# A change to a kernel

A Trainium2 kernel in Tile. Each change is traced through the code before it is run; then its result is given, and at the end why.

## The inputs

The reference program's inputs, by name, type and shape:

~~~text
x: float32 [2708, 256]
adj: float32 [2708, 2708]
L0_gnn_W: float32 [256, 256]
L0_gnn_B: float32 [256]
L0_ffn_Wg: float32 [256, 8]
L0_ffn_bg: float32 [8]
L0_ffn_W1: float32 [8, 256, 1024]
L0_ffn_b1: float32 [8, 1024]
L0_ffn_W2: float32 [8, 1024, 256]
L0_ffn_b2: float32 [8, 256]
L1_gnn_W: float32 [256, 256]
L1_gnn_b: float32 [256]
L1_ffn_W1: float32 [256, 1024]
L1_ffn_b1: float32 [1024]
L1_ffn_Wg: float32 [1024, 8]
L1_ffn_bg: float32 [8]
L1_ffn_Wd: float32 [8, 1024, 256]
L1_ffn_bd: float32 [8, 256]
L2_gnn_W: float32 [256, 256]
L2_gnn_attn_src: float32 [1, 256]
L2_gnn_attn_dst: float32 [1, 256]
L2_ffn_Wr: float32 [256, 8]
L2_ffn_br: float32 [8]
L2_ffn_W1: float32 [8, 256, 512]
L2_ffn_b1: float32 [8, 512]
L2_ffn_W2: float32 [8, 512, 256]
L2_ffn_b2: float32 [8, 256]
L2_ffn_gamma: float32 [256]
L2_ffn_beta: float32 [256]
L3_gnn_W: float32 [256, 256]
L3_gnn_a_l: float32 [4, 64]
L3_gnn_a_r: float32 [4, 64]
L3_ffn_weight: float32 [256, 256]
L3_ffn_bias: float32 [256]
~~~

## The kernel

This version passes the check below. Parts that the changes do not touch are left out, as marked.

~~~python
from contextlib import ExitStack
import concourse.bass as bass
import concourse.tile as tile
from concourse import mybir
from concourse.masks import make_identity
from concourse._compat import with_exitstack
F32 = mybir.dt.float32
U8 = mybir.dt.uint8
I32 = mybir.dt.int32
AF = mybir.ActivationFunctionType
ALU = mybir.AluOpType
AX = mybir.AxisListType
P = 128
N = 2708
# ... lines 15 to 17 left out
NT = (N + P - 1) // P
W = 512
Q = P // 4
FULL, LAST = N // P, N % P
SKIP = Q - LAST
assert 0 < LAST <= Q and FULL == NT - 1
GROUPS = [range(0, 9), range(9, 16), range(16, NT)]
GROUPS1 = [range(0, 8), range(8, 16), range(16, NT)]
GMAX = max(len(q) for q in GROUPS)
CHUNKS = [(c, min(W, N - c)) for c in range(0, N, W)]
EPS = 1e-5
BIG = 1e30
def rows(t):
    return min(P, N - t * P)
# ... lines 32 to 34 left out
def load_tiles(nc, dst, tiles, src, first=0):
    done = []
    full = [t for t in tiles if rows(t) == P]
    if full:
        t0, m = full[0], len(full)
        done.append(nc.sync.dma_start(
            dst[:, t0 - first : t0 - first + m, :],
            src[t0 * P : (t0 + m) * P, :].rearrange("(t p) d -> p t d", p=P)))
    for t in tiles:
        if rows(t) < P:
            done.append(nc.sync.dma_start(dst[: rows(t), t - first, :],
# ... lines 46 to 48 left out
def adj_ffn4(ctx: ExitStack, tc: tile.TileContext, a: dict, out: bass.AP):
    nc = tc.nc
    v, s, g, te = nc.vector, nc.scalar, nc.gpsimd, nc.tensor
    const = ctx.enter_context(tc.tile_pool(name="const", reuse_waits="tile", bufs=1))
# ... lines 53 to 69 left out
    ident = const.tile([P, P], F32, name="ident")
    make_identity(nc, ident)
# ... lines 72 to 79 left out
    fold = const.tile([P, Q], F32, name="fold")
    v.tensor_reduce(fold[:, :, None], ident.rearrange("p (q z) -> p z q", z=Q), AX.X, ALU.add)
# ... lines 82 to 97 left out
    def pin(last=None):
        pinned.append(tc.keep_in_program_order(
# ... lines 100 to 119 left out
    def stats(tiles, src=None, by_log=False):
        G = len(tiles)
# ... lines 122 to 135 left out
    def norm_to(dst, t, i, st):
        v.tensor_scalar(dst, x[: rows(t), t, :], st[0][: rows(t), i, 0:1],
                        st[1][: rows(t), i : i + 1], op0=ALU.subtract, op1=ALU.mult)
    shifts = []
    def shift(st, G):
        nb = small.tile([P, G], F32, name="nb", tag=f"nb{G}", bufs=2)
        i = v.scalar_tensor_tensor(nb, st[0][:, :, 0], -1.0, st[1], op0=ALU.mult, op1=ALU.mult)
        shifts.append(i.ins.name)
        return nb
    def turn_to(xT, xn, r, bank=None):
        p = ps_tmp() if bank is None else bank
        for c in range(DC):
            te.transpose(p[:, c * P : c * P + r], xn[:, c * P : (c + 1) * P], ident[:r, :r])
# ... lines 149 to 167 left out
    def norm_stretch(xT, c0, w, by_log=False):
        own = tiles_of(c0, w)
        st = stats([t for t, _, _ in own], by_log=by_log)
        nb = shift(st, len(own)) if by_log else None
        for i, (t, k, r) in enumerate(own):
            xn = work.tile([P, D], F32, name="xn")[:r]
            if by_log:
                s.activation(xn, x[:r, t, :], AF.Identity, scale=st[1][:r, i : i + 1],
                             bias=nb[:r, i : i + 1])
            else:
                norm_to(xn, t, i, st)
            turn_to(xT[:, :, k : k + r], xn, r)
        return own
    def times(xT, k, r, w_sb, n, bank=None):
        p = ps_tmp() if bank is None else bank
        for c in range(DC):
            te.matmul(p[:r, :n], lhsT=xT[:, c, k : k + r], rhs=w_sb[:, c, :n],
                      start=(c == 0), stop=(c == DC - 1))
        return p[:r, :n]
    def score_columns(wa, n0, vec, nh, col):
        dk = D // nh
        for c in range(DC):
            o = work.tile([P, D], F32, name="o")
            v.tensor_tensor(o, wa[:, c, :n0], vec, ALU.mult)
            v.tensor_reduce(wa[:, c, col : col + nh], o.rearrange("p (h d) -> p h d", h=nh),
                            AX.X, ALU.add)
    def last_sums(p, cols, values, n):
        for j in range(NT):
            r, z = rows(j), j % 4 * Q
            te.matmul(p[z : z + Q, :n], lhsT=cols[:r, j, :], rhs=values(j, r), start=(j < 4),
                      stop=(j >= NT - 4), tile_position=(0, z))
        o = work.tile([P, D + 1], F32, name="last", bufs=1)
        s.copy(o[:, :n], p[:, :n])
        p = ps_tmp()
        te.matmul(p[:LAST, :n], lhsT=fold[:, SKIP:], rhs=o[:, :n], start=True, stop=True)
        return p[:LAST, :n]
    def spread_out(values):
        n = values.shape[1]
        p = ps_tmp()
        for z in range(0, P, Q):
            te.matmul(p[z : z + Q, :n], lhsT=ident[:LAST, :Q], rhs=values[:LAST, :], start=True,
                      stop=True, tile_position=(0, z))
        s.copy(values, p[:, :n])
    def last_rows(dst, parts):
        g.memset(dst, 1.0)
        for q, k, c0, w in parts:
            nc.sync.dma_start(dst[q * Q : q * Q + LAST, k : k + w],
                              a["adjT"][FULL * P :, c0 : c0 + w])
    def last_product(p, q, weights, k, values, stop=True):
        te.matmul(p, lhsT=weights[q * Q : q * Q + LAST, k : k + P],
                  rhs=values[q * Q : q * Q + LAST, : p.shape[1]], start=False, stop=stop,
                  tile_position=(q * Q, 0))
    def by_turns(own):
        return [(n, t, k) for z in range(2) for n, (t, k, _) in enumerate(own) if n % 2 == z]
    def last_columns(dst):
        v.memset(dst[:, FULL, :], 1.0)
        nc.sync.dma_start(dst[:, :FULL, :], a["adjT"][: FULL * P, N - Q :].rearrange(
            "(t p) c -> p t c", p=P))
        nc.sync.dma_start(dst[:LAST, FULL, :], a["adjT"][FULL * P :, N - Q :])
    def first_max(gt, vals, nt):
        mx = gt.tile([P, nt, 1], F32, name="g_mx", tag=f"g_mx{nt}")
        v.tensor_reduce(mx, vals, AX.X, ALU.max)
        c = gt.tile([P, nt, E], F32, name="g_c", tag=f"g_c{nt}")
        v.tensor_tensor(c, vals, mx.to_broadcast([P, nt, E]), ALU.is_ge)
        v.tensor_tensor(c, c, rev.to_broadcast([P, nt, E]), ALU.mult)
        cm = gt.tile([P, nt, 1], F32, name="g_cm", tag=f"g_cm{nt}")
        v.tensor_reduce(cm, c, AX.X, ALU.max)
        oh = gt.tile([P, nt, E], F32, name="g_oh", tag=f"g_oh{nt}")
        v.tensor_tensor(oh, c, cm.to_broadcast([P, nt, E]), ALU.is_equal)
        return oh, mx
    def softmax8(gt, vals, nt):
        mx = gt.tile([P, nt, 1], F32, name="s_mx", tag=f"s_mx{nt}")
        v.tensor_reduce(mx, vals, AX.X, ALU.max)
        e = gt.tile([P, nt, E], F32, name="s_e", tag=f"s_e{nt}")
        v.tensor_tensor(e, vals, mx.to_broadcast([P, nt, E]), ALU.subtract)
        lnexp(e, e, AF.Exp)
        sm = gt.tile([P, nt, 1], F32, name="s_sm", tag=f"s_sm{nt}")
        v.tensor_reduce(sm, e, AX.X, ALU.add)
        v.reciprocal(sm, sm)
        v.tensor_tensor(e, e, sm.to_broadcast([P, nt, E]), ALU.mult)
        return e
    def top2_weights(gt, vals, nt):
        oh1, v1 = first_max(gt, vals, nt)
        rest = gt.tile([P, nt, E], F32, name="g_rest", tag=f"g_rest{nt}")
        v.scalar_tensor_tensor(rest, oh1, -BIG, vals, op0=ALU.mult, op1=ALU.add)
        oh2, v2 = first_max(gt, rest, nt)
        e2 = gt.tile([P, nt, 1], F32, name="g_e2", tag=f"g_e2{nt}")
        v.tensor_tensor(e2, v2, v1, ALU.subtract)
        lnexp(e2, e2, AF.Exp)
        w1 = gt.tile([P, nt, 1], F32, name="g_w1", tag=f"g_w1{nt}")
        v.tensor_scalar(w1, e2, 1.0, None, op0=ALU.add)
        v.reciprocal(w1, w1)
        v.tensor_tensor(e2, e2, w1, ALU.mult)
        return (oh1, w1), (oh2, e2)
    def hidden(hT, xnT, w1, b1, c0, w, HC):
        for f in range(HC):
            p = ps_tmp()
            for c in range(DC):
                te.matmul(p[:, :w], lhsT=w1[:, c, f * P : (f + 1) * P], rhs=xnT[:, c, c0 : c0 + w],
                          start=(c == 0), stop=(c == DC - 1))
            i = s.activation(hT[:, f, :w], p[:, :w], AF.Gelu, bias=b1(f))
        return i
    def running(dst, vec, first):
        v.tensor_tensor_scan(dst, all_ones[:, :E], vec, first, ALU.mult, ALU.add)
    def route(pool, hot, G, first_row, last_rows, known):
        m = pool.tile([P, G + 1, E], F32, name="r_m")
        v.memset(m[:, G, :], 0.0)
        if len(hot) > 1:
            v.tensor_tensor(m[:, :G, :], hot[0], hot[1], ALU.add)
        else:
            v.tensor_copy(m[:, :G, :], hot[0])
        if last_rows < P:
            v.tensor_tensor(m[:, G - 1, :], m[:, G - 1, :], tail_ok.to_broadcast([P, E]), ALU.mult)
# ... lines 281 to 294 left out
        known.append((None, total))
        at = pool.tile([P, G, len(hot)], F32, name="r_at")
        for k, oh in enumerate(hot):
            to = pool.tile([P, G, E], F32, name="r_to")
            v.tensor_tensor(to, oh, pos, ALU.mult)
            v.tensor_reduce(at[:, :, k : k + 1], to, AX.X, ALU.add)
        ix = pool.tile([P, G, len(hot)], I32, name="r_ix")
        v.tensor_copy(ix, at)
        return ix
    def blocks(pool, brief, known, NB, B, name, done=None, full=False):
        M = B // P
        most = (N + B - 1) // B
# ... lines 307 to 310 left out
        for i, (start, held) in enumerate(known[:-1]):
            if was is None:
                v.tensor_tensor(vec[:, 1, :], start, held, ALU.subtract)
# ... lines 314 to 316 left out
            v.tensor_tensor(move, start, held, ALU.subtract)
            v.tensor_tensor(vec[:, 2 * i + 1, :], move, was, ALU.subtract)
            v.tensor_copy(vec[:, 2 * i, :], held)
# ... lines 320 to 326 left out
        v.tensor_tensor(c, rest[:, :, None].to_broadcast([P, E, most]),
                        steps[B, full][:, None, :most].to_broadcast([P, E, most]), ALU.is_gt)
# ... lines 329 to 375 left out
    def scatter(dst, ix, src, bound, group):
        i = g.indirect_dma_start(out=dst, out_offset=bass.IndirectOffsetOnAxis(ap=ix, axis=0),
# ... lines 378 to 381 left out
        scattered.setdefault(group, []).append(i.ins)
# ... lines 383 to 386 left out
    def gather(dst, src, ix, bound, group, past):
        i = g.indirect_dma_start(out=dst, out_offset=None, in_=src,
# ... lines 389 to 394 left out
    def expert_of(item):
        return nc.values_load(item[0][0][0:1, item[1] : item[1] + 1], engines=[mybir.EngineType.SP],
                              min_val=0, max_val=E - 1,
                              skip_runtime_bounds_check_because="at most E - 1 by a minimum")
    class Blocks:
        def __init__(self, pool, given, weights):
            self.pool, self.given = pool, given
            self.weights, self.ahead, self.rows, self.at = weights, [], [], [0, 0]
            self.late = None
            self.ik, self.ok = "taken0", "given0"
        def fetch(self, item):
            self.ahead.append(self.weights(self.at[0], expert_of(item)))
            self.at[0] += 1
        def fetch_rows(self, item):
            (_, ix, _), b, past, src, full = item
            pool, bufs = (self.pool, 2) if self.at[1] % 5 < 2 else (self.late, 3)
            self.at[1] += 1
# ... lines 412 to 416 left out
            self.rows.append(xs)
        def turn(self, pool, xs, after=None):
            xT = pool.tile([P, DC, 2 * P], F32, name="xTs", bufs=2)
            p = pools["psum"].tile([P, W], F32, name="turned", bufs=1)
            for k in range(2):
                for c in range(DC):
                    i = te.transpose(p[:, (c * 2 + k) * P : (c * 2 + k + 1) * P],
                                     xs[:, k, c * P : (c + 1) * P], ident)
# ... lines 425 to 472 left out
    class Units(Blocks):
# ... lines 474 to 481 left out
        def fetch_names(self, item):
# ... lines 483 to 486 left out
            self.named.append((m, src.shape[0]))
        def fetch_rows(self):
# ... lines 489 to 494 left out
            self.rows.append((m, h))
        def turn(self, pool, h):
            hT = pool.tile([P, HC, P], F32, name="hTs", bufs=3)
            for f in range(0, HC, 4):
                p = ps_acc()
                for i in range(4):
                    te.transpose(p[:, i * P : (i + 1) * P], h[:, (f + i) * P : (f + i + 1) * P], ident)
# ... lines 502 to 555 left out
    before = const.tile([P, P], F32, name="before")
    v.memset(before, 1.0)
    g.affine_select(before, before, pattern=[[1, P]], compare_op=ALU.is_gt, fill=0.0, base=0,
# ... lines 559 to 566 left out
    taken = [tc.dram_tile([2 * N, XW], F32, name="taken0"), tc.dram_tile([N, 2], F32, name="taken1")]
    given = [tc.dram_tile([2 * N, D], F32, name="given0"), tc.dram_tile([N, D], F32, name="given1")]
# ... lines 569 to 572 left out
    held = sum(rows(t) for q in GROUPS[:-1] for t in q)
    NA, MOST = 9, (2 * N - E) // (2 * P) + E
    assert NA <= -(-(2 * held - E * (2 * P - 1)) // (2 * P))
    ALWAYS = 15
    with ExitStack() as l0:
        hw = l0.enter_context(tc.tile_pool(name="h0", side="right", reuse_waits="tile", bufs=1))
# ... lines 579 to 592 left out
        gp = gnn.enter_context(tc.tile_pool(name="g0", reuse_waits="tile", bufs=3))
# ... lines 594 to 602 left out
        def send(tiles):
            G = len(tiles)
# ... lines 605 to 614 left out
            for i, t in enumerate(tiles):
# ... lines 616 to 624 left out
                gated.append(made.ins.name)
# ... lines 626 to 631 left out
            for i, t in enumerate(tiles):
                r = rows(t)
                for k in range(2):
                    scatter(taken[0], ix[:r, i, k : k + 1], xr[:r, i, k, :], 2 * N - 1, "taken0")
# ... lines 636 to 664 left out
        for tiles in GROUPS:
            end = tiles is GROUPS[-1]
            own = [(t, (t - tiles[0]) * P, P) for t in tiles if t < FULL]
# ... lines 668 to 672 left out
            for j in range(FULL):
                r = rows(j)
                ad = gp.tile([P, GMAX * P], F32, name="adrow", bufs=5)[:r, :w]
                i = nc.sync.dma_start(ad, a["adjT"][j * P : j * P + r, c0 : c0 + w])
                reads.append(i.ins.name)
                if begin and j % 2 == 0:
                    for t0 in (j,) if j < FULL - 3 else (j, j + 2) if j == FULL - 3 else ():
                        front(t0)
                if begin and j == FULL - 2:
                    spread_out(msg[:, FULL, :])
                if j == (FULL - 2 if begin else 12):
                    cols = [gp.tile([P, GMAX * P], F32, name=name, tag=name, bufs=bufs)[
                        :, : (1 + max(k for _, k in places.values())) * P]
                            for name, bufs in (("adrow", 5), ("y", 3), ("wt", 4))]
                    last_rows(cols[0], [(places[n][0], places[n][1] * P, c0 + n * P,
                                         min(2, len(own) - n) * P) for n in range(0, len(own), 2)])
                    weigh(*cols, P)
                    for n, t, _ in by_turns(own):
                        last_product(acc[n // 2][:, n % 2, :], places[n][0], cols[2],
                                     places[n][1] * P, msg[:, FULL, :], False)
# ... lines 693 to 695 left out
                for p, pair in zip(acc, pairs):
                    for n in pair:
# ... lines 698 to 700 left out
                        te.matmul(p[:q, n - pair[0], :], lhsT=wt[:, k : k + q],
                                  rhs=msg[:r, j, :], start=(j == 0 and n == pair[0]),
                                  stop=(j == FULL - 1 and n == pair[-1]))
                if end and j == 2:
                    cols = [gp.tile([P, GMAX * P], F32, name=name, tag=name, bufs=bufs)[
                        :, : NT * Q].rearrange("p (t c) -> p t c", c=Q)
                            for name, bufs in (("adrow", 5), ("y", 3), ("wt", 4))]
                    last_columns(cols[0])
                    weigh(*cols, P)
                    last = last_sums(acc[-1].rearrange("p k d -> p (k d)"), cols[2],
                                     lambda j, r: msg[:r, j, :], D)
                    v.tensor_tensor(x[:LAST, FULL, :], x[:LAST, FULL, :], last, ALU.add)
                if end and j == NT - 5:
                    past = list(scattered["taken0"])
                    items = [(full, b, past, taken[0][: 2 * held], True) for b in range(NA)]
# ... lines 716 to 719 left out
            for p, pair in zip(acc, pairs):
                if pair[0] == len(own):
                    continue
                t, m, q = own[pair[0]][0], len(pair), own[pair[-1]][2]
                v.tensor_tensor(x[:q, t : t + m, :], x[:q, t : t + m, :], p[:q, :m, :], ALU.add)
            if end:
# ... lines 726 to 729 left out
                    tc.tile_pool(name="c0", side="right", reuse_waits="tile", bufs=1))
                hcs.append(hc)
                own_rows.append(behind_gate.enter_context(
# ... lines 733 to 743 left out
        cs = hp.tile([P, N], F32, name="cs")
        left, read = [], []
        halves = [(j, c0) for j in range(NT) for c0 in (0, N // 2)]
# ... lines 747 to 749 left out
        def beside(b):
            if b == NA + 3:
                left.append(blocks_left(rest[2], MOST))
            while read:
                j, c0, ad = read.pop(0)
                r, sums = rows(j), cs[:, c0 : c0 + N // 2]
# ... lines 756 to 759 left out
            while halves and len(read) < (3 if b < NA else 2):
                j, c0 = halves.pop(0)
                ad = hp.tile([P, N // 2], F32, name="adhalf", bufs=3)
                behind_outputs(nc.sync.dma_start(
                    ad[: rows(j)], a["adjT"][j * P : j * P + rows(j), c0 : c0 + N // 2]))
                read.append((j, c0, ad))
# ... lines 766 to 768 left out
        for q, t0, t1 in ((P, 0, FULL), (LAST, FULL, NT)):
# ... lines 770 to 777 left out
    mp = ctx.enter_context(tc.tile_pool(name="mask", reuse_waits="tile", bufs=1))
    mask = mp.tile([P, NT, N], U8, name="mask")
    diag = mp.tile([P, NT, P], U8, name="diag")
    known = [(None, none)]
    held = sum(rows(t) for q in GROUPS1[:-1] for t in q)
    NA, MOST = 9, (N - E) // P + E + 1
    assert NA <= -(-(held - E * (P - 1)) // P)
    ALWAYS = 15
    with ExitStack() as l1:
# ... lines 787 to 798 left out
        gp = gnn.enter_context(tc.tile_pool(name="g1", reuse_waits="tile", bufs=2))
        wg = gt.tile([P, HC, Q], F32, name="wg", bufs=1)
# ... lines 801 to 806 left out
        def both(tiles):
            for t0 in tiles[::2]:
# ... lines 809 to 812 left out
                for some, r in ([(two, P)] if rows(two[-1]) == P else
                                [(two[:-1], P), (two[-1:], rows(two[-1]))]):
                    if not some:
                        continue
                    xs = x[:r, some[0] : some[-1] + 1, :]
                    for k in range(2):
                        i = v.tensor_tensor(xs, xs, o[:r, some[0] - t0 : some[-1] + 1 - t0,
# ... lines 820 to 825 left out
        def send1(tiles):
            G = len(tiles)
# ... lines 828 to 832 left out
            for i0 in range(0, G, 2):
# ... lines 834 to 843 left out
                for f in range(HC):
                    q = f % 4 * Q
                    te.matmul(p[q : q + Q, :w], lhsT=wg[:, f, :], rhs=hT[:, f, :w],
                              start=(f < 4), stop=(f >= HC - 4), tile_position=(0, q))
# ... lines 848 to 850 left out
                for i, k, r in own:
                    o = p[:r, (i - i0) * E : (i - i0 + 1) * E]
                    te.matmul(o, lhsT=lT[:, k : k + r], rhs=fold[:, :E], start=True, stop=True)
                    v.tensor_tensor(lg[:r, i, :], o, bg[:r], ALU.add)
                for i, k, r in own:
                    t, h = tiles[i], gt.tile([P, HC * P], F32, name="hrow", bufs=2)
                    for f in range(0, HC, 4):
                        p = ps_tmp()
                        for z in range(4):
                            te.transpose(p[:r, z * P : (z + 1) * P], hT[:, f + z, k : k + r], ident)
                        v.tensor_copy(h[:r, f * P : (f + 4) * P], p[:r, :])
                    g.dma_start(hid[t * P : t * P + r, :], h[:r])
            pin()
            probs = softmax8(gt, lg, G)
            sel, best = first_max(gt, probs, G)
            g.tensor_copy(names[:, :, 0:1].bitcast(I32), choice1[:, t0 : t0 + G, :])
            v.tensor_copy(names[:, :, 1:2], best)
            ix = route(gt, (sel,), G, t0 * P, rows(tiles[-1]), known)
            for i, t in enumerate(tiles):
                r = rows(t)
                scatter(taken[1], ix[:r, i, :], names[:r, i, :], N - 1, "taken1")
        psum_pool(sums, 4, 0)
        gsum = sums.enter_context(
            tc.tile_pool(name="gsum", reuse_waits="tile", bufs=1, space=bass.MemoryType.PSUM))
        norm_project(gp, w_l1,
                     lambda t, r, p: s.activation(sup[:r, t, :], p, AF.Copy,
                                                  scale=deg[:r, t : t + 1]), both, True)
        hid = tc.dram_tile([N, HC * P], F32, name="hid")
        work1 = Units(hw, given[1], weights1, hid)
        for tiles in GROUPS1:
            end = tiles is GROUPS1[-1]
            own = [(t, (t - tiles[0]) * P, P) for t in tiles if t < FULL]
            c0, w = tiles[0] * P, own[-1][1] + P
            pairs = banks(tiles)
            acc = [gsum.tile([P, 2, D], F32, name="acc2", bufs=4) for _ in pairs]
            def grow(p, t, m, q):
                o = work.tile([P, 2, D], F32, name="o2", bufs=2)[:q, :m, :]
                v.tensor_tensor(o, p, deg[:q, t : t + m, None].to_broadcast([q, m, D]), ALU.mult)
                v.tensor_tensor(o, o, b_l1[:q, None, :].to_broadcast([q, m, D]), ALU.add)
                v.scalar_tensor_tensor(x[:q, t : t + m, :], o, 0.0, x[:q, t : t + m, :],
                                       op0=ALU.max, op1=ALU.add)
            for j in range(NT):
                r = rows(j)
                if j == FULL:
                    r = P
                    if tiles is GROUPS1[0]:
                        spread_out(sup[:, FULL, :])
                ad = gp.tile([P, 8 * P], F32, name="adrow", tag="adrow", bufs=4)[:r, :w]
                if j < FULL:
                    nc.sync.dma_start(ad, a["adjT"][j * P : j * P + r, c0 : c0 + w])
                else:
                    last_rows(ad, [(q, 0, c0, w) for q in range(P // Q)])
                v.tensor_scalar(mask[:r, j, c0 : c0 + w], ad, 0.0, None, op0=ALU.is_gt)
                for t, k, q in own:
                    if t == j:
                        v.tensor_tensor(ad[:, k : k + r], ad[:, k : k + r], ident[:r, :r], ALU.add)
                        v.tensor_scalar(diag[:r, j, :r], ad[:, k : k + r], 0.0, None, op0=ALU.is_gt)
                if end and j == NT - 5:
                    past = list(scattered["taken1"])
                    work1.begin([(full, b, past, taken[1][:held], True) for b in range(NA)])
                if end and j == 2:
                    cols = gp.tile([P, 8 * P], F32, name="adlast", tag="adrow", bufs=4)[
                        :, : NT * Q].rearrange("p (t c) -> p t c", c=Q)
                    last_columns(cols)
                    v.tensor_scalar(mask[:, :FULL, FULL * P :], cols[:, :FULL, SKIP:], 0.0, None,
                                    op0=ALU.is_gt)
                    own_cols = cols[:LAST, FULL, SKIP:]
                    v.tensor_scalar(mask[:LAST, FULL, FULL * P :], own_cols, 0.0, None, op0=ALU.is_gt)
                    v.tensor_tensor(own_cols, own_cols, ident[:LAST, :LAST], ALU.add)
                    v.tensor_scalar(diag[:LAST, FULL, :LAST], own_cols, 0.0, None, op0=ALU.is_gt)
                    last = last_sums(acc[-1].rearrange("p k d -> p (k d)"), cols,
                                     lambda j, r: sup[:r, j, :], D)
                    grow(last[:, None, :], FULL, 1, LAST)
                if j == FULL:
                    for n, t, k in by_turns(own):
                        last_product(acc[n // 2][:, n % 2, :], n // 2, ad, k, sup[:, FULL, :],
                                     n == pairs[n // 2][-1])
                    continue
                for p, pair in zip(acc, pairs):
                    for n in pair:
                        if n == len(own):
                            continue
                        _, k, q = own[n]
                        te.matmul(p[:q, n - pair[0], :], lhsT=ad[:, k : k + q],
                                  rhs=sup[:r, j, :], start=(j == 0 and n == pair[0]), stop=False)
            for p, pair in zip(acc, pairs):
                if pair[0] < len(own):
                    t, m = own[pair[0]][0], len(pair)
                    grow(p[:, :m, :], t, m, P)
            if end:
                sums.close()
                gnn.close()
                psum_pool(l1, 3, 3)
                wbs["pool"] = l1.enter_context(
                    tc.tile_pool(name="w1", side="right", reuse_waits="tile", bufs=1))
                hc = l1.enter_context(
                    tc.tile_pool(name="c1", side="right", reuse_waits="tile", bufs=1))
                work1.more()
            send1(tiles)
            if tiles is GROUPS1[-2]:
                full = blocks(hw, gt, known, NA, P, "A", full=True)
        rest = blocks(hw, gt, known, MOST - NA, P, "B", done=full[2])
        gate.close()
        past = list(scattered["taken1"])
        items = [(rest, b, past, taken[1], False) for b in range(ALWAYS)]
        more = [(rest, b, past, taken[1], False) for b in range(ALWAYS, MOST - NA)]
        left = []
        def beside(b):
            if b == NA + 4:
                left.append(blocks_left(rest[2], MOST))
                as_bc = row_bc(work, "L2_gnn_attn_src", D, "elu_e")
                ad_bc = row_bc(work, "L2_gnn_attn_dst", D, "elu_e")
                g.dma_start(w_l2[:, :, :D], a["L2_gnn_WT"].rearrange("(c p) n -> p c n", p=P))
                score_columns(w_l2, D, as_bc, 1, D)
                score_columns(w_l2, D, ad_bc, 1, D + 1)
        work1.run(hc, items, beside)
        work1.run_rest(hc, more, left[0], ALWAYS)
    def elu_add(o, t, q):
        e = work.tile([P, D], F32, name="elu_e")[:q]
        v.tensor_scalar(e, o, 0.0, None, op0=ALU.min)
        lnexp(e, e, AF.Exp)
        v.scalar_tensor_tensor(x[:q, t, :], o, 0.0, x[:q, t, :], op0=ALU.max, op1=ALU.add)
        v.scalar_tensor_tensor(x[:q, t, :], e, -1.0, x[:q, t, :], op0=ALU.add, op1=ALU.add)
    def row_scores(kept, scores, t0, n):
        p = ps_tmp()
        te.transpose(p[:n, :P], scores, ident)
# ... lines 977 to 979 left out
    def row_factor(dst, kept, h, t0, n):
        nc.sync.dma_start(dst.rearrange("p (t c) -> p t c", c=P), kept[t0 : t0 + n, h : h + 1, :]
                          .rearrange("t h c -> h t c").to_broadcast([P, n, P]))
        lnexp(dst, dst, AF.Exp, scale=0.8)
    NH, DK, WIDE = 4, D // 4, 2 * W
    with tc.tile_pool(name="t3", reuse_waits="tile", bufs=1) as t3:
        arena = t3.tile([P, DC * N], F32, name="arena")
# ... lines 987 to 1009 left out
        with tc.tile_pool(name="g2", reuse_waits="tile", bufs=1) as gp:
            hh = gp.tile([P, NT, D + 1], F32, name="hh")
            G = gp.tile([P, NT, 1], F32, name="G")
# ... lines 1013 to 1015 left out
            for tiles in FOURS:
# ... lines 1017 to 1031 left out
                for i, (t, k, r) in enumerate(own):
                    ps.append(times(xT, k, r, w_l2, D + 2, ps_acc()))
# ... lines 1034 to 1041 left out
            spread_out(hh[:, FULL, :])
            spread_out(G[:, FULL, :])
# ... lines 1044 to 1061 left out
            def turned(t, q, summed=None):
# ... lines 1063 to 1068 left out
                for c in range(DC):
                    te.transpose(p[:, c * P : c * P + q], xn[:, c * P : (c + 1) * P], ident[:q, :q])
                    dst, src = xnT[:, c, t * P : t * P + q], p[:, c * P : c * P + q]
                    if summed is None:
                        s.copy(dst, src)
                    else:
                        s.activation(dst, src, AF.Copy, accum_out=xsum[:, c, summed : summed + 1])
# ... lines 1076 to 1081 left out
            v.tensor_scalar(wr, wr, 1.0 / N, None, op0=ALU.mult)
            t0, seen, todo = 0, 0, []
            for n in (5, 5, 5, 4, 2):
# ... lines 1085 to 1088 left out
                for j in range(NT):
                    r = P
                    e = gp.tile([P, 5 * P], F32, name="e", bufs=4)
                    v.scalar_tensor_tensor(e[:r, :w], Rb[:r, c0 : c0 + w], G[:r, j, :],
                                           mask[:r, j, c0 : c0 + w], op0=ALU.max, op1=ALU.mult)
                    for n, ((t, k, q), p) in enumerate(zip(own, acc)):
                        if j == FULL:
                            last_product(p[:, : D + 1], n % 4, e, k, hh[:, FULL, :])
# ... lines 1097 to 1102 left out
                if c0 == 0:
                    score_columns(wa, D, row_bc(work, "L3_gnn_a_r", D, "elu_e"), NH, D)
                    score_columns(wa, D, row_bc(work, "L3_gnn_a_l", D, "elu_e"), NH, D + NH)
                    es = gp.tile([P, NT, Q], F32, name="es")
                    v.tensor_tensor(es[:, :FULL], Rb[:, None, N - Q : N].to_broadcast([P, FULL, Q]),
                                    G[:, :FULL].to_broadcast([P, FULL, Q]), ALU.max)
                    v.tensor_tensor(es[:, :FULL], es[:, :FULL], mask[:, :FULL, N - Q :], ALU.mult)
                    v.scalar_tensor_tensor(es[:LAST, FULL], Rb[:LAST, N - Q : N], G[:LAST, FULL],
                                           mask[:LAST, FULL, N - Q :], op0=ALU.max, op1=ALU.mult)
                    made.append(result(FULL, LAST, last_sums(
                        ps_tmp(), es, lambda j, r: hh[:r, j, :], D + 1)))
                if t0 == FULL:
                    break
                for it in made:
# ... lines 1117 to 1119 left out
                    todo.append(rest)
# ... lines 1121 to 1147 left out
            most = float(-(-N * 5 // (4 * E))) / N
# ... lines 1149 to 1153 left out
            v.tensor_tensor(over[:, :, :E], them, it, ALU.is_gt)
# ... lines 1155 to 1160 left out
            at = gp.tile([P, 2, 1], F32, name="at")
            o = gp.tile([P, 2, E], F32, name="oe")
            v.tensor_tensor(o, picked, count[:, None, :E].to_broadcast([P, 2, E]), ALU.mult)
            v.tensor_reduce(at, o, AX.X, ALU.add)
            ix = tp.tile([P, 2], I32, name="ix")
            v.tensor_copy(ix, at[:, :, 0])
# ... lines 1167 to 1185 left out
        gp = g3.enter_context(tc.tile_pool(name="g3", reuse_waits="tile", bufs=1))
        wh = gp.tile([P, NT, NH, DK + 1], F32, name="wh")
        g.memset(wh[:, NT - 1], 0.0)
        G = gp.tile([P, NT, NH, 1], F32, name="G")
        slow = arena[:, : 4 * WIDE].rearrange("p (b k n) -> p b k n", b=2, k=2)
        dT = arena[:, 4 * WIDE : 4 * WIDE + 2 * W].rearrange("p (b n) -> p b n", b=2)
        stretches = [[(c, W) for c in (c0, c0 + W)] for c0 in range(0, N - WIDE, WIDE)]
        rest = N - len(stretches) * WIDE
        first = (rest // 2 + P - 1) // P * P
        stretches.append([(N - rest, first), (N - rest + first, rest - first)])
        turns = [(halves, pair) for halves in stretches for pair in range(2)]
        def next_rows(m):
            halves, pair = turns[m]
            c0, w = halves[0][0], sum(q for _, q in halves)
            for k in range(2):
                n = (w + P - 1) // P
                row_factor(slow[:, m % 2, k, : n * P], kept3, 2 * pair + k, c0 // P, n)
            return slow[:, m % 2]
        def factors(t0, t1):
            lnexp(G[:, t0:t1, :, 0], wh[:, t0:t1, :, DK], AF.Exp, scale=-0.8)
            lnexp(wh[:, t0:t1, :, DK], wh[:, t0:t1, :, DK], AF.Exp)
        H2 = 512
        H2C = H2 // P
        with tc.tile_pool(name="h2", reuse_waits="tile", bufs=2) as hp:
# ... lines 1210 to 1231 left out
            v.scalar_tensor_tensor(wd[:, 0, :], picked[:, 0, :], wts[:, 0, :], o, op0=ALU.mult,
                                   op1=ALU.add)
            p = ps_tmp()
            te.transpose(p[:E, :P], wd[:, 0, :], ident)
            wT = hp.tile([E, P], F32, name="wT")
            v.tensor_copy(wT, p[:E, :P])
            p = ps_tmp()
            te.matmul(p[:, :D], lhsT=wT, rhs=b2, start=True, stop=True)
            bias = hp.tile([P, D], F32, name="b2w", bufs=1)
            v.tensor_copy(bias, p[:, :D])
            def units(c0, w):
                hT = []
                for k in range(2):
                    h = hp.tile([P, H2C, W], F32, name="hT", bufs=2)
                    i = hidden(h, xnT, w1[:, k], lambda f: b1s[:, k, f : f + 1], c0, w, H2C)
                    hT.append(h)
                return hT, i
            def outputs(own, hT, y):
                for i, (t, q0, r) in enumerate(own):
                    p = ps_acc()
                    for k in range(2):
                        for f in range(H2C):
                            te.matmul(p[:r, :D], lhsT=hT[k][:, f, q0 : q0 + r], rhs=w2[:, k, f, :],
                                      start=(k + f == 0), stop=(k == 1 and f == H2C - 1))
                    v.scalar_tensor_tensor(y[:r, i, :], x[:r, t, :], mrs[:r, t, 1:2], p[:r, :D],
                                           op0=ALU.mult, op1=ALU.add)
                    v.scalar_tensor_tensor(y[:r, i, :], y[:r, i, :], mrs[:r, t, 0:1], bias[:r],
                                           op0=ALU.add, op1=ALU.add)
            def finish(own, y, by_log=False):
                tiles = [t for t, _, _ in own]
                st = stats(tiles, y, by_log)
                nb = shift(st, len(own))
                for i, (t, q0, r) in enumerate(own):
                    o = work.tile([P, D], F32, name="o")[:r]
                    s.activation(o, y[:r, i, :], AF.Identity, scale=st[1][:r, i : i + 1],
                                 bias=nb[:r, i : i + 1])
                    v.tensor_tensor(o, o, gam[:r], ALU.mult)
                    v.tensor_tensor(o, o, bet[:r], ALU.add)
                    v.tensor_tensor(x[:r, t, :], x[:r, t, :], o, ALU.add)
                st = stats(tiles, by_log=by_log)
                nb = shift(st, len(own))
                for i, (t, q0, r) in enumerate(own):
                    s.activation(y[:r, i, :], x[:r, t, :], AF.Identity, scale=st[1][:r, i : i + 1],
                                 bias=nb[:r, i : i + 1])
            def front(own, y, c0, w):
                xT = gp.tile([P, DC, W], F32, name="xT4", bufs=1)
                for i, (t, k, r) in enumerate(own):
                    turn_to(xT[:, :, k : k + r], y[:r, i, :], r)
                sc = gp.tile([P, 4, NH], F32, name="sc", bufs=1)
                g.memset(sc, 0.0)
                for i, (t, k, r) in enumerate(own):
                    p = times(xT, k, r, wa, D + 2 * NH)
# ... lines 1284 to 1289 stand in the diff
            parts = CHUNKS[:-2] + [(CHUNKS[-2][0], 3 * P), (CHUNKS[-2][0] + 3 * P, W + CHUNKS[-1][1] - 3 * P)]
            for c0, w in parts:
                own = tiles_of(c0, w)
                end = c0 + w == N
                hT, i = units(c0, w)
                if end:
                    pin(i.ins.name)
                    ahead = next_rows(0)
                    factors(0, was[0][0][0])
                if was is not None:
                    finish(*was[:2], end)
                y = gp.tile([P, 4, D], F32, name="y", bufs=2)
                outputs(own, hT, y)
                if was is not None:
                    front(*was)
                    for t in range(NT) if was[2] == 0 else ():
                        r = rows(t)
                        g.tensor_copy(mask[:r, t, t * P : t * P + r], diag[:r, t, :r])
                if end:
                    factors(was[0][0][0], own[0][0])
                was = (own, y, c0, w)
        sums.close()
        with tc.tile_pool(name="g3e", reuse_waits="tile", bufs=1) as ge, ExitStack() as sums:
            psum_pool(sums, 2, 0)
            wf = mat(ge, "L3_ffn_weightT", D)
            bf = row_bc(ge, "L3_ffn_bias", D, into=b_l1)
            def close(oT, hf, i, t, k, q, end=False):
                p = ps_tmp()
                for pair in range(2):
                    te.transpose(p[:q, pair * P : (pair + 1) * P], oT[:, pair, hf, k : k + q], ident)
                te.transpose(p[:q, D : D + P], dT[:, hf, k : k + q], ident)
                rs = small.tile([P, NH], F32, name="rs4")
                v.reciprocal(rs[:q], p[:q, D : D + P].rearrange("p (h z) -> p h z", z=Q)[:, :, 0])
                o = work.tile([P, D], F32, name="o")[:q]
                if end:
                    v.tensor_tensor(o.rearrange("p (h d) -> p h d", h=NH),
                                    p[:q, :D].rearrange("p (h d) -> p h d", h=NH),
                                    rs[:q, :, None].to_broadcast([q, NH, DK]), ALU.mult)
                for h in range(0 if end else NH):
                    s.activation(o[:, h * DK : (h + 1) * DK], p[:q, h * DK : (h + 1) * DK],
                                 AF.Copy, scale=rs[:q, h : h + 1])
                if not end:
                    elu_add(o, t, q)
                    return
                e = work.tile([P, D], F32, name="elu_e")[:q]
                s.activation(e, o, AF.Relu, scale=-1.0)
                lnexp(e, e, AF.Exp, scale=-1.0)
                v.scalar_tensor_tensor(x[:q, t, :], o, 0.0, x[:q, t, :], op0=ALU.max, op1=ALU.add)
                v.scalar_tensor_tensor(x[:q, t, :], e, -1.0, x[:q, t, :], op0=ALU.add, op1=ALU.add)
            def last(tiles, end=False):
                for g0 in range(0, len(tiles), 4):
                    some = tiles[g0 : g0 + 4]
                    c0 = some[0] * P
                    xT = (ge.tile([P, WIDE], F32, name="e", bufs=7).rearrange(
                        "p (c n) -> p c n", c=DC) if end else
                        gp.tile([P, DC, W], F32, name="xT4", bufs=1))
                    own = norm_stretch(xT, c0, some[-1] * P + rows(some[-1]) - c0, end)
                    for t, k, r in own:
                        if end:
                            g.tensor_tensor(x[:r, t, :], x[:r, t, :], bf[:r], ALU.add)
                    for t, k, r in own:
                        p = times(xT, k, r, wf, D)
                        o = work.tile([P, D], F32, name="o")
                        if not end:
                            v.tensor_tensor(o[:r], p, bf[:r], ALU.add)
                            p = o[:r]
                        v.tensor_tensor(o[:r], p, x[:r, t, :], ALU.add)
                        nc.sync.dma_start(out[t * P : t * P + r, :], o[:r])
            def finish_front():
                own = was[0]
                front(*was)
                factors(own[0][0], own[-1][0] + 1)
            todo = [lambda: finish(*was[:2], True), finish_front]
            for m, (halves, pair) in enumerate(turns):
                c0, w = halves[0][0], sum(q for _, q in halves)
                Rb = ahead
                if m + 1 < len(turns):
                    ahead = next_rows(m + 1)
                num = pools["psum"].tile([P, 2, W], F32, name="num", bufs=2)
# ... lines 1369 to 1375 stand in the diff
                    es = []
                    for k in range(2):
                        e = ge.tile([P, WIDE], F32, name="e", bufs=7)
                        v.scalar_tensor_tensor(e[:r, :w], Rb[:r, k, :w], G[:r, j, 2 * pair + k, :],
                                               mask[:r, j, c0 : c0 + w], op0=ALU.max, op1=ALU.mult)
# ... lines 1381 to 1401 stand in the diff
                if pair == 0:
                    oT = ge.tile([P, 2, 2, W], F32, name="oT", bufs=1)
                for hf, (h0, q) in enumerate(halves):
                    s.copy(oT[:, pair, hf, :q], num[:, hf, :q])
                    z, y = 2 * Q * hf, 2 * Q * pair
                    s.copy(dT[y : y + 2 * Q, hf, :q], den[z : z + 2 * Q, :q])
                if pair == 0:
                    continue
                end = m + 1 == len(turns)
                for hf, (h0, q) in enumerate(halves):
                    for i, (t, k, r) in enumerate(tiles_of(h0, q)):
                        todo.append(lambda oT=oT, hf=hf, i=i, t=t, k=k, r=r, end=end:
                                    close(oT, hf, i, t, k, r, end))
                    if not end:
                        todo.append(lambda h0=h0, q=q: last([t for t, _, _ in tiles_of(h0, q)]))
            pools["spare"] = 0
            for f in todo:
                f()
            for h0, q in turns[-1][0]:
                last([t for t, _, _ in tiles_of(h0, q)], True)
        g3.close()
_AS_THEY_ARE = [
    "x", "L0_gnn_W", "L0_gnn_B", "L0_ffn_Wg", "L0_ffn_bg",
    "L1_gnn_W", "L1_gnn_b", "L1_ffn_W1", "L1_ffn_Wg", "L1_ffn_bg",
    "L2_gnn_attn_src", "L2_gnn_attn_dst", "L2_ffn_Wr", "L2_ffn_br", "L2_ffn_W1", "L2_ffn_W2",
    "L2_ffn_b2", "L2_ffn_gamma", "L2_ffn_beta", "L3_gnn_a_l", "L3_gnn_a_r", "L3_ffn_bias",
]
def kernel(**inputs):
    import numpy as np
    import concourse.bacc as bacc
    from concourse.bass_utils import run_bass_kernel_spmd
    given = {name: np.asarray(z) for name, z in inputs.items()}
    laid = {name: given[name] for name in _AS_THEY_ARE}
    laid["adjT"] = given["adj"].T
    laid["xT"] = given["x"].T
    laid["L2_gnn_WT"] = given["L2_gnn_W"].T
    laid["L3_gnn_WT"] = given["L3_gnn_W"].T
    laid["L3_ffn_weightT"] = given["L3_ffn_weight"].T
    laid["L2_ffn_b1"] = given["L2_ffn_b1"].reshape(E, -1, P).transpose(2, 0, 1)
    def by_partition(w):
        return w.reshape(E, -1, P, w.shape[-1]).transpose(0, 2, 1, 3).reshape(E, P, -1)
    laid["L0_ffn_W1b"] = np.concatenate(
        [by_partition(given["L0_ffn_W1"]), given["L0_ffn_b1"].reshape(E, -1, P).transpose(0, 2, 1)],
        axis=2)
    for name, w, b in (("L0_ffn_W2p", "L0_ffn_W2", "L0_ffn_b2"), ("L1_ffn_Wdp", "L1_ffn_Wd", "L1_ffn_bd")):
        laid[name] = np.concatenate(
            [by_partition(given[w]), np.repeat(given[b][:, None, :], P, axis=1)], axis=2)
    laid["L1_ffn_b1"] = given["L1_ffn_b1"].reshape(-1, P).T
    nc = bacc.Bacc("TRN2", target_bir_lowering=False, num_devices=1)
    arrays, aps = {}, {}
    for name, z in laid.items():
# ... lines 1453 to 1456 left out
    out = nc.dram_tensor("out_0", (N, D), F32, kind="ExternalOutput").ap()
# ... lines 1458 to 1461 left out
~~~

## The check

Each version is built for the chip and then run in the instruction-level simulator with its race detector on. The run must end, and the outputs must be finite and agree with the reference within bounds. A version can fail by a data race, a semaphore race, a deadlock, NaN or inf, wrong values, a read of memory that it has not written, or a refusal by the build. The simulator fills memory that was never written with NaN and refuses most reads of bytes that still belong to an earlier tile. Tile gives a tile its slot at its first write; tiles of one tag take their slots in the order in which the code first writes them, while other ready work may be reordered; a deadlock over slots is found when the kernel is built. The race detector takes semaphore waits and drains, with what follows from them, as order. Queue order serves between TensorE's matmuls and transposes, except in the row-tile case below; on another engine it does not order a compute instruction's write after an earlier compute instruction's read, whatever the distance. It also counts as data races, when nothing orders them, two engines on one PSUM bank and 32-partition quadrant, reads included; two matmuls from different row tiles of one tiling mode into one bank and quadrant; and two Pool instructions in which different Q7 cores both read or both write the same 16 partitions, the cores being counted from each operand's start partition. A wait on an engine's compute instruction covers its earlier compute instructions. Most reads of SBUF or PSUM bytes last written under another tensor's name are refused, padding included.

## Change 1, to the kernel above

~~~diff
--- before.py
+++ after.py
@@ -1284,6 +1284,8 @@
                     s.copy(wh[:r, t, :, :DK], p[:, :D].rearrange("p (h d) -> p h d", h=NH))
                     s.copy(wh[:r, t, :, DK], p[:, D : D + NH])
                     s.copy(sc[:r, i, :], p[:, D + NH :])
+                if own[-1][0] == FULL:
+                    spread_out(wh[:, FULL].rearrange("p h d -> p (h d)"))
                 n = len(own) * NH
                 row_scores(kept3, sc.rearrange("p t h -> p (t h)")[:, :n], own[0][0] * NH, n)
             was = None
@@ -1369,7 +1371,7 @@
                 den = pools["psum"].tile([P, W], F32, name="den", bufs=2)
                 held = []
                 for j in range(NT):
-                    r = rows(j)
+                    r = P
                     if m == 0:
                         v.tensor_tensor(wh[:r, j, :, :DK], wh[:r, j, :, :DK],
                                         wh[:r, j, :, DK : DK + 1].to_broadcast([r, NH, DK]), ALU.mult)
@@ -1381,21 +1383,24 @@
                         es.append(e)
                     for hf, (h0, q) in enumerate(halves):
                         for k, e in enumerate(es):
+                            some, at = ((slice(0, P), None) if j < FULL else
+                                        (slice(hf * Q, hf * Q + LAST), (hf * Q, k * DK)))
                             te.matmul(num[k * DK : (k + 1) * DK, hf, :q],
-                                      lhsT=wh[:r, j, 2 * pair + k, :DK],
-                                      rhs=e[:r, h0 - c0 : h0 - c0 + q],
-                                      start=(j == 0), stop=(j == NT - 1))
-                    held.append((j, r, es))
+                                      lhsT=wh[some, j, 2 * pair + k, :DK],
+                                      rhs=e[some, h0 - c0 : h0 - c0 + q],
+                                      start=(j == 0), stop=(j == NT - 1), tile_position=at)
+                    held.append((j, slice(0, P) if j < FULL else slice(2 * Q, 2 * Q + LAST), es))
                     if j % 2 == 0 and j < NT - 1:
                         continue
-                    for i, ri, es in held:
+                    for i, some, es in held:
                         for hf, (h0, q) in enumerate(halves):
                             for k, e in enumerate(es):
                                 z = Q * (2 * hf + k)
                                 te.matmul(den[z : z + Q, :q],
-                                          lhsT=wh[:ri, i, 2 * pair + k, DK : DK + 1].to_broadcast([ri, Q]),
-                                          rhs=e[:ri, h0 - c0 : h0 - c0 + q],
-                                          start=(i == 0), stop=(i == NT - 1), tile_position=(0, z))
+                                          lhsT=wh[some, i, 2 * pair + k, DK : DK + 1]
+                                          .to_broadcast([some.stop - some.start, Q]),
+                                          rhs=e[some, h0 - c0 : h0 - c0 + q],
+                                          start=(i == 0), stop=(i == NT - 1), tile_position=(some.start, z))
                     held = []
                     if j > 2 and todo:
                         todo.pop(0)()
~~~

### Trace

1. The hunks, in diff order.
- Hunk 1: in `front`, `spread_out(wh[:, FULL]...)` is added when `own[-1][0] == FULL`. It touches one `ps_tmp()` bank, `ident`, and all 128 partitions of `wh[:, 21]`.
- Hunk 2: `r = rows(j)` becomes `r = P`, which alters the `m == 0` scaling of `wh` and the build of `e` (reads of `Rb`, `G`, `mask`, `wh`).
- Hunk 3: at j = FULL the `num` matmuls read partitions `hf*Q .. hf*Q+LAST` with `tile_position=(hf*Q, k*DK)`; the `den` matmuls read partitions 64..83 with row position 64. `held` now carries a slice.

2. Constants. N = 2708, NT = 22, FULL = 21, LAST = 2708 - 2688 = 20, Q = 32. The `NH, DK, WIDE = 4, D // 4, 2 * W` line together with `num[k * DK : (k + 1) * DK` for two k over `P` rows gives DK = 64 and D = 256. One `wh` row is 4 × 65 = 260 fp32.

3. Hunk 1: is the spread legal, and is it early enough? `front` for the last part runs only in `finish_front`. The parts end with (2048, 384) and (2432, 276), so the last `own` is tiles 19, 20, 21 and the condition is true once.
 `spread_out` issues four matmuls, z = 0, 32, 64, 96, with `lhsT=ident[:LAST, :Q]` and `rhs=values[:20, :]`. The output is 260 columns, within one bank. All use row position 0 and separate quadrants, so no row-tile conflict arises. Each has `start=True`; the Trainium skill's PSUM page states that the clearing covers only the quadrants written, so each group is independent.
 Rows 20..31 of each quadrant come out zero, since `ident[:20, 20:32]` is zero. The source rows were written by the two `s.copy(wh[:r, t, ...` lines. `s.copy(values, p[:, :n])` then rewrites all 128 partitions from PSUM, and Tile tracks the dependence on the matmuls that read the rows.

4. Does the spread precede the exponentials? `finish_front` calls `front(*was)` and then `factors(own[0][0], own[-1][0] + 1)`. So `G[:, 21]` and `wh[:, 21, :, DK]` are made from the spread scores on all 128 partitions. In the m = 0 loop `todo.pop(0)()` fires first at j = 3 (`finish`) and then at j = 5 (`finish_front`). The reads of `wh[:, 21]` and `G[:, 21]` come at j = 21. That order holds in the code, and `wh` and `G` are replicated properly.

5. Hunk 2, the scaling. At m = 0, j = 21, `wh[:128, 21, :, :DK]` is multiplied by `wh[:128, 21, :, DK:DK+1]`. Both were written on all 128 partitions by step 3. The column is exp of the score, or 1 for the zero rows. This closes on `s.copy(values, p[:, :n])`.

6. Hunk 2, the mask. The line
 `v.scalar_tensor_tensor(e[:r, :w], Rb[:r, k, :w], G[:r, j, ...], mask[:r, j, c0 : c0 + w], ...)`
 now reads `mask[0:128, 21, c0:c0+w]`. Who wrote those bytes?
 In layer 1, at j = FULL, `r = P`, and `last_rows(ad, [(q, 0, c0, w) for q in range(P // Q)])` places the 20 rows in all four quadrants. `v.tensor_scalar(mask[:r, j, c0 : c0 + w], ad, ...)` then writes all 128 partitions.
 Which columns? `own` filters `t < FULL`, and `w = own[-1][1] + P`. Groups 0..7, 8..15 and 16..21 give columns 0..1023, 1024..2047, and 2048 with w = 4·128 + 128 = 640, ending at 2687. So row tile 21 is written on 128 partitions only for columns 0..2687.

7. Columns 2688..2707 of row tile 21. The printed writers are `mask[:, :FULL, FULL * P :]`, which excludes row tile 21; `mask[:LAST, FULL, FULL * P :]`, partitions 0..19; and in layer 3 `g.tensor_copy(mask[:r, t, t * P : t * P + r], diag[:r, t, :r])`, with r = `rows(21)` = 20, again partitions 0..19. No printed line writes `mask[20:128, 21, 2688:2708]`.
 Did the earlier code read them? Layer 2's main loop covers 5+5+5+4+2 = 21 tiles, stopping at column 2687, and its last column goes through `mask[:LAST, FULL, N - Q :]`. Layer 3 formerly used `rows(21)` = 20. So the passing code never needed those bytes.

8. Does layer 3 reach those columns? `stretches` has c0 = 0 and 1024 of width 1024, then `rest` = 660 and `first` = 384, giving (2048, 384) and (2432, 276).
 - m = 0, 1: columns 0..1023, all written.
 - m = 2, 3: columns 1024..2047, all written.
 - m = 4, 5: c0 = 2048, w = 660, columns 2048..2707.
 At m = 4, j = 21 the vector instruction reads `mask[0:128, 21, 2048:2708]`, with partitions 20..127 of the last 20 columns unwritten. The read is certain on any schedule. Lines 787 to 798 and 801 to 806 are left out; a filling of `mask` there cannot be excluded, but no printed code calls for one.

9. Would a fill rescue the result? At m = 4, hf = 1, `some` is slice(32, 52), and `e[some, 384:660]` includes local columns 640..659, which are columns 2688..2707. So partitions 32..51 of exactly these bytes enter `num`, and partitions 64..83 enter `den`. A constant fill would give finite wrong attention weights for the last 20 nodes. Only a replicated block with the self-loops would be right, and the diagonal copy writes just partitions 0..19.

10. Hunk 3, PSUM banks and positions. `num` is [P, 2, 512] fp32, so each `hf` has its own 2 KiB bank. At j = 21, hf = 0 uses row position 0 and hf = 1 row position 32, hence different banks. Within a bank, k = 0 and 1 use one row position and disjoint pairs of quadrants. The preceding j = 20 matmuls span 128 rows, another tiling mode. `den` at j = 21 uses row position 64 for all four z, in one bank but four quadrants. Operand partitions start at 0, 32 and 64, matching `tile_position`. No conflict of row tiles of one mode appears.

11. Hunk 3, `held`. At j = 20 (even, below 21) the loop continues; at j = 21 both entries flush, with `to_broadcast([128, Q])` and `to_broadcast([20, Q])`, and `stop` falls at i = 21. Shapes agree.

12. Weighing. The spread, factors, positions and banks hold. The widened `mask` read does not: at m = 4, j = 21 it should meet bytes that no printed line writes under that name. That is expected first, as a refused read of unwritten memory. Wrong values are second, should a left-out line fill the block.

Verdict before the run: it reads memory that it has not written, or goes out of bounds (chance of passing: 4 in 100).

### Result

The version read memory that it had not written, or went out of bounds.

~~~text
RuntimeError: Attempt to read data for sbuf tensor mask_4765 (id: 661) accessed memory that's potentially conflicting with
  - adrow_1370 (line 675, id: 252)
~~~

## Trying a fix

Steps 7 to 9 found it: `mask_4765` (id 661) is the `mask` read at m = 4, j = 21; `adrow_1370` (line 675, id 252) is layer 0's `ad`, the last writer recorded there. Fill all partitions, then replicate `diag`: ones alone would give wrong weights.

~~~diff
--- before.py
+++ after.py
@@ -916,7 +916,10 @@
                                     op0=ALU.is_gt)
                     own_cols = cols[:LAST, FULL, SKIP:]
-                    v.tensor_scalar(mask[:LAST, FULL, FULL * P :], own_cols, 0.0, None, op0=ALU.is_gt)
+                    v.tensor_scalar(mask[:, FULL, FULL * P :], cols[:, FULL, SKIP:], 0.0, None,
+                                    op0=ALU.is_gt)
                     v.tensor_tensor(own_cols, own_cols, ident[:LAST, :LAST], ALU.add)
                     v.tensor_scalar(diag[:LAST, FULL, :LAST], own_cols, 0.0, None, op0=ALU.is_gt)
+                    for z in range(Q, P, Q):
+                        v.tensor_copy(mask[z : z + LAST, FULL, FULL * P :], diag[:LAST, FULL, :LAST])
                     last = last_sums(acc[-1].rearrange("p k d -> p (k d)"), cols,
                                      lambda j, r: sup[:r, j, :], D)
~~~

`last_columns` fills all 128 partitions of `cols[:, FULL, :]`, so the wider write reads only written bytes. Three copies put the self-loops at partitions 32, 64 and 96; layer 2 reads only partitions 0..19 of this block, which stay without self-loops until the Pool copy. No space is added. The remaining risk is a second fault in the row positions of `num` and `den`, or in the spread, that the refused read hid. Chance of passing: 85 in 100.

The patched version passed the check.

The patch cures the fault: the adjacency block and its self-loops are in every quadrant that `num` and `den` read, and the passing run fits that, though it was not run on a chip. The copies were tested only together with the full-width write. The copy at `z` = 96 serves no result: layer 2 reads this block at partitions 0..19 only, and the matmuls of layer 3 read row tile 21 at partitions 0..19, 32..51 and 64..83.

## Why change 1 failed

Most reads of bytes of an earlier tile before the new tile writes them are refused, this `mask` read included; the rule is the check's. Before the change `r = rows(j)` = 20 kept the read inside the written partitions.

By the code, a chip would be harmed too: partitions 32..51 of these bytes reach `num` and 64..83 reach `den`, so stale bytes would become mask factors.

The trace in hindsight. The trace's verdict was right. Steps 6 to 8 decided it, and the recount agrees: 640 written columns against 660 read, with only partitions 0..19 written in the last 20. Step 8 left open whether the left-out lines 787 to 798 and 801 to 806 fill `mask`; the message shows that the read still met another tile's bytes. The message names `mask` but neither m nor j; these follow from the code. Step 9 asked for replicas with self-loops, and the patched version supplies them by copies of `diag`. The spread in `front` and the row positions of step 10 stand unchanged in the patched version, which clears them in the simulator only.

To carry over. When a partial row tile's reads are widened from its valid rows to all 128 partitions, check for every column range which line writes the extra partitions, the last columns included where a separate path writes them, and, where those partitions enter a result, that they hold the right values, a diagonal set apart included.
